# Reordering of the tail of the Vector engine's attention step: value norms, score maximum, routing rank and logit work

A Trainium2 kernel in raw Bass, reviewed for correctness before it was run.

## The reference

~~~python
import numpy as np
import jax
import jax.numpy as jnp
def _softmax(x, axis=-1):
    return jax.nn.softmax(x, axis=axis)
def _gelu(x):
    return jax.nn.gelu(x, approximate=True)
def _silu(x):
    return jax.nn.silu(x)
def _sigmoid(x):
    return jax.nn.sigmoid(x)
def _layernorm(x, axis=-1, eps=1e-05):
    m = jnp.mean(x, axis=axis, keepdims=True)
    v = jnp.var(x, axis=axis, keepdims=True)
    return (x - m) / jnp.sqrt(v + eps)
def _scatter_add(tgt, idx, src, axis=0):
    return tgt.at[idx].add(src)
def _segment_sum(src, seg, n):
    return jax.ops.segment_sum(src, seg, n)
kernel_name = 'mk_perceiver_d1_seqx_r4_e1e522'
def setup_inputs(seed: int=0):
    np.random.seed(seed)
    _w = jnp.asarray
    def _rec_inputs():
        import jax
        import jax.numpy as jnp
        _rk = jax.random.key(seed)
        x = -0.0003929 + 0.9999 * jax.random.normal(jax.random.fold_in(_rk, 1), (64, 64, 256), jnp.float32)
        _lenS = 64 - jax.random.randint(jax.random.fold_in(_rk, 7), (64,), 0, max(1, 64 // 4) + 1, jnp.int32)
        _lenS2 = 256 - jax.random.randint(jax.random.fold_in(_rk, 8), (64,), 0, max(1, 256 // 4) + 1, jnp.int32)
        _ctx_768P = jax.random.normal(jax.random.fold_in(_rk, 11), (64, 16, 192), jnp.float32)
        _ctx_768c = jax.random.dirichlet(jax.random.fold_in(_rk, 511), 0.3 * jnp.ones((16,), jnp.float32), (64, 256))
        _ctx_768t = jnp.einsum('bsk,bkd->bsd', _ctx_768c, _ctx_768P)
        _ctx_768t = _ctx_768t * jax.lax.rsqrt(jnp.mean(jnp.square(_ctx_768t)) + 1e-12) * 0.953939
        ctx_768 = -7.36909e-05 + 0.999899 * (_ctx_768t + 0.3 * jax.random.normal(jax.random.fold_in(_rk, 611), (64, 256, 192), jnp.float32))
        return (x, ctx_768)
    x, ctx_768 = _rec_inputs()
    def _L0_xattn_setup():
        import jax, jax.numpy as jnp
        import numpy as np
        EPS = 1e-08
        key = jax.random.key(seed)
        kv, kt, k1, k2, k3, k4 = jax.random.split(key, 6)
        B, S = (16, 256)
        VD, TD, H = (256, 192, 128)
        visual_features = jax.random.normal(kv, (B, S, VD), dtype=jnp.float32)
        text_features = jax.random.normal(kt, (B, S, TD), dtype=jnp.float32)
        Wv = jax.random.normal(k1, (H, VD), dtype=jnp.float32) * (1.0 / np.sqrt(VD))
        bv = jax.random.normal(k2, (H,), dtype=jnp.float32) * 0.01
        Wt = jax.random.normal(k3, (H, TD), dtype=jnp.float32) * (1.0 / np.sqrt(TD))
        bt = jax.random.normal(k4, (H,), dtype=jnp.float32) * 0.01
        return {'visual_features': visual_features, 'text_features': text_features, 'Wv': Wv, 'bv': bv, 'Wt': Wt, 'bt': bt}
    _L0_xattn_all = _L0_xattn_setup()
    _L0_xattn_in = {k: v for k, v in _L0_xattn_all.items() if k in ('Wv', 'bv', 'Wt', 'bt')}
    del _L0_xattn_all
    def _L0_attn_setup():
        import jax, jax.numpy as jnp
        import numpy as np
        D_MODEL = 256
        NUM_HEADS = 16
        HEAD_DIM = D_MODEL // NUM_HEADS
        B, S = (2, 512)
        EPS = 1e-08
        key = jax.random.key(seed)
        ks = jax.random.split(key, 9)
        sc = 1.0 / np.sqrt(D_MODEL)
        return {'x': jax.random.normal(ks[0], (B, S, D_MODEL), jnp.float32), 'wq': jax.random.normal(ks[1], (D_MODEL, D_MODEL), jnp.float32) * sc, 'bq': jax.random.normal(ks[2], (D_MODEL,), jnp.float32) * 0.01, 'wk': jax.random.normal(ks[3], (D_MODEL, D_MODEL), jnp.float32) * sc, 'bk': jax.random.normal(ks[4], (D_MODEL,), jnp.float32) * 0.01, 'wv': jax.random.normal(ks[5], (D_MODEL, D_MODEL), jnp.float32) * sc, 'bv': jax.random.normal(ks[6], (D_MODEL,), jnp.float32) * 0.01, 'wo': jax.random.normal(ks[7], (D_MODEL, D_MODEL), jnp.float32) * sc, 'bo': jax.random.normal(ks[8], (D_MODEL,), jnp.float32) * 0.01}
    _L0_attn_all = _L0_attn_setup()
    _L0_attn_in = {k: v for k, v in _L0_attn_all.items() if k in ('wq', 'bq', 'wk', 'bk', 'wv', 'bv', 'wo', 'bo')}
    del _L0_attn_all
    def _L0_ffn_setup():
        import jax, jax.numpy as jnp
        import numpy as np
        B, S, D, E, F = (2, 512, 256, 14, 512)
        key = jax.random.key(seed)
        k = jax.random.split(key, 4)
        h = jax.random.normal(k[0], (B, S, D), dtype=jnp.float32)
        router_w = jax.random.normal(k[1], (D, E), dtype=jnp.float32) * 0.02
        w1 = jax.random.uniform(k[2], (E, D, F), dtype=jnp.float32, minval=-1.0, maxval=1.0) * float(np.sqrt(6.0 / D))
        w2 = jax.random.uniform(k[3], (E, F, D), dtype=jnp.float32, minval=-1.0, maxval=1.0) * float(np.sqrt(6.0 / F))
        b1 = jnp.zeros((E, F), dtype=jnp.float32)
        b2 = jnp.zeros((E, D), dtype=jnp.float32)
        return {'h': h, 'router_w': router_w, 'w1': w1, 'b1': b1, 'w2': w2, 'b2': b2}
    _L0_ffn_all = _L0_ffn_setup()
    _L0_ffn_in = {k: v for k, v in _L0_ffn_all.items() if k in ('router_w', 'w1', 'b1', 'w2', 'b2')}
    del _L0_ffn_all
    return {'x': x, 'ctx_768': ctx_768, 'L0_xattn_Wv': _L0_xattn_in['Wv'], 'L0_xattn_bv': _L0_xattn_in['bv'], 'L0_xattn_Wt': _L0_xattn_in['Wt'], 'L0_xattn_bt': _L0_xattn_in['bt'], 'L0_attn_wq': _L0_attn_in['wq'], 'L0_attn_bq': _L0_attn_in['bq'], 'L0_attn_wk': _L0_attn_in['wk'], 'L0_attn_bk': _L0_attn_in['bk'], 'L0_attn_wv': _L0_attn_in['wv'], 'L0_attn_bv': _L0_attn_in['bv'], 'L0_attn_wo': _L0_attn_in['wo'], 'L0_attn_bo': _L0_attn_in['bo'], 'L0_ffn_router_w': _L0_ffn_in['router_w'], 'L0_ffn_w1': _L0_ffn_in['w1'], 'L0_ffn_b1': _L0_ffn_in['b1'], 'L0_ffn_w2': _L0_ffn_in['w2'], 'L0_ffn_b2': _L0_ffn_in['b2']}
def reference(x, ctx_768, L0_xattn_Wv, L0_xattn_bv, L0_xattn_Wt, L0_xattn_bt, L0_attn_wq, L0_attn_bq, L0_attn_wk, L0_attn_bk, L0_attn_wv, L0_attn_bv, L0_attn_wo, L0_attn_bo, L0_ffn_router_w, L0_ffn_w1, L0_ffn_b1, L0_ffn_w2, L0_ffn_b2):
    import jax
    import jax.numpy as jnp
    def _L0_xattn_ref(visual_features, text_features, Wv, bv, Wt, bt):
        import jax, jax.numpy as jnp
        import numpy as np
        EPS = 1e-08
        v = jnp.einsum('bsd,hd->bsh', visual_features, Wv) + bv
        t = jnp.einsum('bsd,hd->bsh', text_features, Wt) + bt
        dots = jnp.einsum('bih,bjh->bij', v, t)
        vn = jnp.linalg.norm(v, axis=-1)
        tn = jnp.linalg.norm(t, axis=-1)
        denom = jnp.maximum(vn[:, :, None] * tn[:, None, :], EPS)
        return dots / denom
    def _L0_attn_ref(x, wq, bq, wk, bk, wv, bv, wo, bo):
        import jax, jax.numpy as jnp
        import numpy as np
        D_MODEL = 256
        NUM_HEADS = 16
        HEAD_DIM = D_MODEL // NUM_HEADS
        B, S = (2, 512)
        EPS = 1e-08
        b, s, d = x.shape
        h, hd = (NUM_HEADS, HEAD_DIM)
        def proj(w, bias):
            return (jnp.einsum('bsd,ed->bse', x, w) + bias).reshape(b, s, h, hd).transpose(0, 2, 1, 3)
        q = proj(wq, bq)
        k = proj(wk, bk)
        v = proj(wv, bv)
        scores = jnp.einsum('bhqd,bhkd->bhqk', q, k) / np.sqrt(hd)
        attn = jax.nn.softmax(scores, axis=-1)
        o = jnp.einsum('bhqk,bhkd->bhqd', attn, v)
        v_norm_sq = jnp.sum(v * v, axis=-1, keepdims=True)
        align = jnp.sum(o * v, axis=-1, keepdims=True) / (v_norm_sq + EPS)
        o = o - align * v
        o = o.transpose(0, 2, 1, 3).reshape(b, s, d)
        return jnp.einsum('bsd,ed->bse', o, wo) + bo
    def _L0_ffn_ref(h, router_w, w1, b1, w2, b2):
        import jax, jax.numpy as jnp
        import numpy as np
        B, S, D, E, F = (2, 512, 256, 14, 512)
        Bb, Ss, Dd = h.shape
        x = h.reshape(-1, Dd)
        logits = x @ router_w
        assignments = jnp.argmax(logits, axis=-1)
        probs = jax.nn.softmax(logits, axis=-1)
        weights = jnp.take_along_axis(probs, assignments[:, None], axis=1)[:, 0]
        hid = jnp.einsum('nd,edf->nef', x, w1) + b1
        hid = jax.nn.gelu(hid, approximate=False)
        all_out = jnp.einsum('nef,efd->ned', hid, w2) + b2
        sel = jnp.take_along_axis(all_out, assignments[:, None, None], axis=1)[:, 0, :]
        moe_out = (sel * weights[:, None]).reshape(Bb, Ss, Dd)
        return moe_out
    x = x + _L0_xattn_ref(_layernorm(x, axis=-1), ctx_768, L0_xattn_Wv, L0_xattn_bv, L0_xattn_Wt, L0_xattn_bt)
    x = x + _L0_attn_ref(_layernorm(x, axis=-1), L0_attn_wq, L0_attn_bq, L0_attn_wk, L0_attn_bk, L0_attn_wv, L0_attn_bv, L0_attn_wo, L0_attn_bo)
    x = x + _L0_ffn_ref(_layernorm(x, axis=-1), L0_ffn_router_w, L0_ffn_w1, L0_ffn_b1, L0_ffn_w2, L0_ffn_b2)
    return x
_drawn_inputs = setup_inputs
def setup_inputs(seed=0):
    import zlib
    import numpy as np
    out = dict(_drawn_inputs(seed))
    spreads = {'L0_ffn_b1': (0.0, 0.68), 'L0_ffn_b2': (0.0, 0.676)}
    factors = {'L0_xattn_bv': 21.271,
     'L0_xattn_bt': 46.176,
     'L0_attn_bq': 8.0,
     'L0_attn_bk': 64.0,
     'L0_attn_bv': 3.406,
     'L0_attn_bo': 2.911}
    for name, (base, spread) in spreads.items():
        noise = np.random.default_rng([zlib.crc32(name.encode()), seed]).standard_normal(out[name].shape)
        drawn = base * np.exp(spread * noise) if base else spread * noise
        out[name] = jnp.asarray(drawn.astype(out[name].dtype))
    for name, factor in factors.items():
        out[name] = (out[name] * factor).astype(out[name].dtype)
    return out
~~~

## The kernel before

This version passed the check below.

Parts that the change does not touch are left out, as marked.

~~~python
from contextlib import ExitStack
import numpy as np
import concourse.bass as bass
from concourse import mybir
F32 = mybir.dt.float32
BF16 = mybir.dt.bfloat16
U32 = mybir.dt.uint32
I32 = mybir.dt.int32
ALU = mybir.AluOpType
ACT = mybir.ActivationFunctionType
AX = mybir.AxisListType
P = 128
B, S, D = 64, 64, 256
SC, DC, H = 256, 192, 128
NH, HD = 16, 16
E, F = 14, 512
NTOK = B * S
NT = NTOK // P
CK = DC // 2
KC = D // P
FC = F // P
HC = P // HD
NPAIR = NH // 2
VW = 2 * (HD + 1)
EW = KC * F + FC * D
NSLOT = NTOK // P + E - 1
REGION = NTOK + P
REC = 264
R_RSTD, R_MEAN, R_VAR, R_PROB, R_TOK = D, D + 1, D + 2, D + 3, D + 4
NOWHERE = 1 << 20
LN_EPS, ATT_EPS, COS_EPS = 1e-5, 1e-8, 1e-8
LO, HI = 8, 28
TURN = 4
def need(engine, semaphore, value, most=None):
    if isinstance(value, int):
        if value <= 0:
            return
        if most is not None:
            value = min(value, most)
    engine.wait_ge(semaphore, value)
# ... lines 41 to 54 left out
def build(nc, x, ctxT, wvT, wtT, xbv, xbt, wqT, wkT, avT, woT, bq, bk, bv, bo, routerT, weights, b1T, b2, out):
    routed = nc.dram_tensor("routed", ((E + 1) * REGION, REC), F32).ap()
    ctx = ExitStack()
    with ctx:
        def sb(name, shape, dtype=F32):
            return ctx.enter_context(nc.sbuf_tensor(name, shape, dtype))
        def sem(name):
            return ctx.enter_context(nc.semaphore(name))
        W = sb("W", [P, E * EW])
# ... lines 64 to 124 left out
        v_swap = sb("v_swap", [P, 2, D])
        vv = sb("vv", [P, D])
        vvsum = sb("vvsum", [P, NH])
        rvv = sb("rvv", [P, 4, NH])
        smax = sb("smax", [P, NH])
        rsum = sb("rsum", [P, NH])
        o_n = sb("o_n", [P, D])
        ov = sb("ov", [P, D])
        dot = sb("dot", [P, NH])
        coef = sb("coef", [P, NH])
        along = sb("along", [P, D])
        o_f = sb("o_f", [P, 2, D])
# ... lines 137 to 140 left out
        x3T = sb("x3T", [P, 2, D])
        rec = sb("rec", [P, 4, REC])
        logit = sb("logit", [P, 2, E])
        top8 = sb("top8", [P, 8])
        arg8 = sb("arg8", [P, 8], U32)
        argf = sb("argf", [P, 2, 1])
        ntop = sb("ntop", [P, 2, 1])
        onehot = sb("onehot", [P, 2, E], BF16)
        earlier = sb("earlier", [P, 2, E], BF16)
        expl = sb("expl", [P, E])
        lsum = sb("lsum", [P, 2, 1])
        ranked = sb("ranked", [P, E])
        rank = sb("rank", [P, 1])
        posf = sb("posf", [P, 1])
        pos = sb("pos", [P, 4, 1], U32)
        counts = sb("counts", [1, E])
        plan_i = sb("plan_i", [1, E], I32)
# ... lines 158 to 166 left out
        psum = ctx.enter_context(nc.psum_tensor("psum", [P, 8 * 512], F32))
        def bank(n, width=512):
            return psum[:, n * 512:n * 512 + width]
        x_in = [sem(f"x_in{n}") for n in range(4)]
        ctx_in = [sem(f"ctx_in{n}") for n in range(4)]
# ... lines 172 to 176 left out
        names = """
# ... lines 178 to 180 left out
            stats_raw stats_ok vareps_ok rstd_ok xn_ok xT_psum xT_ok qk_psum k_ok q_ok
            val_psum val_ok vv_ok vvsum_raw rvv_raw rvv_ok vd_ok s_psum smax_ok centred exp_ok pT_psum pT_ok
            o_psum rsum_ok on_ok ov_ok dot_ok coef_ok along_ok of_ok oT_psum oT_ok wo_psum x3_ok
            bo_added stats3_raw stats3_ok vareps3_ok rstd3_ok x3n_ok x3T_psum x3T_ok l_psum logit_ok
            top_ok arg_ok argf_ok ntop_ok onehot_ok earlier_ok lsum_ok token_ok rank_psum ranked_ok rank_ok
            posf_ok pos_ok count_psum plan plan_ok
            g_token g_xg g_xT_psum g_xT g_h_psum g_h g_hT_psum g_hT g_y_psum g_ysum g_y
        """.split()
# ... lines 189 to 191 left out
        def _(sp):
# ... lines 193 to 213 left out
            def attention_moves(i, k):
                p = k % 2
                if live(i):
                    need(sp, s["s_psum"], i - 1)
                if not isinstance(i, int):
                    half = i - LO
# ... lines 220 to 244 left out
            for e in range(E):
                at = sp.value_load(pad_tab[0:1, e:e + 1], min_val=e * REGION, max_val=e * REGION + NTOK)
                sp.dma_start(routed[bass.ds(at, P), :], pad_rec[:, :]).then_inc(s["pads_out"], 16)
            sp.dma_start(routed[E * REGION:E * REGION + P, :], pad_rec[:, :]).then_inc(s["pads_out"], 16)
            sp.wait_ge(s["pads_out"], 16 * (E + 1))
            for r in range(4):
                sp.wait_ge(rec_out[r], arrivals(NT - 4 + r, r, 4, 16))
            def load_slot(i, k):
                need(sp, y_out[k], arrivals(i - 4, k, 4, 16))
                at = sp.value_load(base_tab[0:1, bass.ds(i, 1)], min_val=0, max_val=E * REGION)
                sp.dma_start(slot_rec[:, k, :], routed[bass.ds(at, P), :]).then_inc(rec_in[k], 16)
            run_steps(sp, load_slot, 0, NSLOT, 8, 40)
# ... lines 257 to 260 left out
        def _(pool):
            for tile, value in ((ident, 0.0), (before16, 1.0), (arena, 0.0), (rec, 0.0), (pad_rec, 0.0)):
                pool.memset(tile[:], value).then_inc(s["zeroed"], 1)
            for tile, value in ((ones, 1.0), (mhalf, -0.5), (eps, LN_EPS), (zero_u, 0), (ones16, 1.0), (earlier, 0.0)):
# ... lines 265 to 273 left out
            pool.iota(slot_no[:, :, :], [[1, NSLOT], [0, E]], base=0, channel_multiplier=0,
                      allow_small_or_imprecise_dtypes=True).then_inc(s["consts_made"], 1)
            pool.iota(region0[:, :], [[REGION, E]], base=0, channel_multiplier=0,
                      allow_small_or_imprecise_dtypes=True).then_inc(s["consts_made"], 1)
            pool.iota(pad_rec[:, R_TOK:R_TOK + 1].bitcast(U32), [[0, 1]], base=NOWHERE, channel_multiplier=0)\
                .then_inc(s["consts_made"], 1)
            pool.wait_ge(s["consts_made"], 13)
            def context_step(i, k):
                t, p = i + 2, k % 2
                if live(t):
                    need(pool, s["a_stats"], t + 1)
                    pool.tensor_tensor(vareps[:, p], mv[:, p, 1:2], eps[:, :], ALU.add).then_inc(s["a_vareps"], 1)
                    need(pool, s["a_vareps"], t + 1)
                    need(pool, s["a_xn"], t - 1)
                    pool.tensor_tensor(rstd[:, p], vareps[:, p], mhalf[:, :], ALU.pow).then_inc(s["a_rstd"], 1)
                u, q = i - 1, (k - 1) % 2
                if live(u):
                    need(pool, s["cos_sbuf"], u + 1)
                    pool.tensor_tensor(rows(u), rows(u), cos[:, q, :], ALU.add).then_inc(s["tok_sum"], 1)
            run_steps(pool, context_step, -2, NT + 1)
            def attention_step(i, k):
                y, w, x, n = i - 3, i - 4, i - 6, i + 2
                if live(x):
                    need(pool, s["pos_ok"], x + 1)
                    need(pool, s["token_ok"], x + 1)
                    need(pool, s["rstd3_ok"], x + 1)
                if live(w):
                    r = (k - 4) % 4
                    need(pool, s["stats3_ok"], w + 1)
                    pool.tensor_tensor(vareps3[:, :], rec[:, r, R_VAR:R_VAR + 1], eps[:, :], ALU.add)\
                        .then_inc(s["vareps3_ok"], 1)
                    pool.tensor_copy(rec[:, r, R_TOK:R_TOK + 1].bitcast(U32), token_ids[:, bass.ds(w, 1)])\
                        .then_inc(s["token_ok"], 1)
                    need(pool, s["vareps3_ok"], w + 1)
                    pool.tensor_tensor(rec[:, r, R_RSTD:R_RSTD + 1], vareps3[:, :], mhalf[:, :], ALU.pow)\
                        .then_inc(s["rstd3_ok"], 1)
                if live(y):
                    need(pool, s["on_ok"], y + 1)
                    pool.tensor_tensor(ov[:, :], o_n[:, :], v_s[:, (k - 3) % 4, :], ALU.mult).then_inc(s["ov_ok"], 1)
                if live(i):
                    need(pool, s["xn_ok"], i + 1)
                    pool.tensor_tensor(rows(i), rows(i), bo_s[:, :], ALU.add).then_inc(s["bo_added"], 1)
                if live(y):
                    need(pool, s["coef_ok"], y + 1)
                    v_y = v_s[:, (k - 3) % 4, :].rearrange("p (h d) -> p h d", h=NH)
                    pool.tensor_tensor(along[:, :].rearrange("p (h d) -> p h d", h=NH), v_y,
                                       coef[:, :].unsqueeze(2).broadcast_to([P, NH, HD]), ALU.mult)\
                        .then_inc(s["along_ok"], 1)
                if live(x):
                    r = (k - 6) % 4
                    pool.indirect_dma_start(out=routed, out_offset=bass.IndirectOffsetOnAxis(ap=pos[:, r, :], axis=0),
                                            in_=rec[:, r, :], in_offset=None).then_inc(rec_out[r], 16)
                if live(i):
                    need(pool, s["val_ok"], i + 1)
                    need(pool, s["vvsum_raw"], i)
                    pool.tensor_tensor(vv[:, :], v_s[:, k % 4, :], v_s[:, k % 4, :], ALU.mult).then_inc(s["vv_ok"], 1)
                if live(n):
                    p = k % 2
                    need(pool, s["stats_ok"], n + 1)
                    pool.tensor_tensor(vareps[:, p], mv[:, p, 1:2], eps[:, :], ALU.add).then_inc(s["vareps_ok"], 1)
                    need(pool, s["vareps_ok"], n + 1)
                    need(pool, s["xn_ok"], n - 1)
                    pool.tensor_tensor(rstd[:, p], vareps[:, p], mhalf[:, :], ALU.pow).then_inc(s["rstd_ok"], 1)
            pool.wait_ge(s["consts_in"], 16 * 10)
            run_steps(pool, attention_step, -2, NT + 6)
            def expert_step(i, k):
                t, r = i + 1, (k + 1) % 4
                if live(i, NSLOT):
                    need(pool, s["g_y"], i + 1)
                    need(pool, s["g_token"], i + 1)
                if live(t, NSLOT):
                    need(pool, rec_in[r], arrivals(t, r, 4, 16))
                    if not isinstance(t, int) or t >= 4:
                        need(pool, y_out[r], arrivals(t - 4, r, 4, 16))
                    pool.tensor_tensor(token_of[:, r, :], slot_rec[:, r, R_TOK:R_TOK + 1].bitcast(U32), zero_u[:, :],
                                       ALU.add).then_inc(s["g_token"], 1)
                if not live(i, NSLOT):
                    return
                pool.indirect_dma_start(
                    out=out, out_offset=bass.IndirectOffsetOnAxis(ap=token_of[:, k, :], axis=0),
                    in_=yout[:, k, :], in_offset=None, bounds_check=NTOK - 1, oob_is_err=False).then_inc(y_out[k], 16)
            run_steps(pool, expert_step, -1, NSLOT, 8, 40)
        @block.vector
        def _(dve):
            dve.wait_ge(s["zeroed"], 5)
            for q in range(2):
                for b in range(2):
                    dve.memset(vd[0:S, q, b, :, HD:HD + 1], 1.0).then_inc(s["vd_ones"], 1)
                    dve.memset(vd[S:P, q, b, :, VW - 1:VW], 1.0).then_inc(s["vd_ones"], 1)
            def context_step(i, k):
                t, n, u = i + 1, i + 2, i - 1
                p, q = (k + 1) % 2, k % 2
                if live(n):
                    need(dve, x_in[(k + 2) % 4], arrivals(n, (k + 2) % 4, 4, 16))
                    need(dve, s["a_vareps"], n - 1)
                    dve.bn_stats(stats[:, q, :], rows(n)).then_inc(s["a_stats_raw"], 1)
                    need(dve, s["a_stats_raw"], n + 1)
                if live(t):
                    need(dve, s["a_rstd"], t + 1)
                    need(dve, s["a_xT_psum"], t - 1)
                    dve.tensor_scalar(xn[:, p, :], rows(t), mv[:, p, 0:1], rstd[:, p], ALU.subtract, ALU.mult)\
                        .then_inc(s["a_xn"], 1)
                if live(n):
                    dve.bn_aggr(mv[:, q, :], stats[:, q, :]).then_inc(s["a_stats"], 1)
                if live(u):
                    need(dve, s["norms_sbuf"], u + 1)
                    dve.reciprocal(rnorm[:, p, :], norm[:, p, :]).then_inc(s["norms_inv"], 1)
                    need(dve, s["norms_inv"], u + 1)
                    need(dve, s["dots_psum"], u + 1)
                    need(dve, s["tok_sum"], u - 1)
                    dve.scalar_tensor_tensor(cos[:, p, :], rnorm[:, p, :], 1.0 / COS_EPS, bank(6 + p, SC),
                                             ALU.min, ALU.mult).then_inc(s["cos_sbuf"], 1)
            run_steps(dve, context_step, -2, NT + 1)
            dve.wait_ge(s["consts_in"], 16 * 10)
            dve.wait_ge(s["consts_made"], 13)
            def attention_step(i, k):
                t, n, u, y, w, z = i + 1, i + 2, i - 1, i - 3, i - 4, i - 5
                r, zp, zr = (k - 4) % 4, (k - 5) % 2, (k - 5) % 4
                o_ps = bank(7, NH * (HD + 1)).rearrange("p (h d) -> p h d", h=NH)
                if live(w):
                    need(dve, s["wo_psum"], w + 1)
                    need(dve, s["bo_added"], w + 1)
                    if not isinstance(w, int) or w >= 4:
                        need(dve, rec_out[r], arrivals(w - 4, r, 4, 16))
                    dve.tensor_tensor(rec[:, r, 0:D], bank(6, D), rows(w), ALU.add).then_inc(s["x3_ok"], 1)
                if live(y):
                    need(dve, s["o_psum"], y + 1)
                    dve.reciprocal(rsum[:, :], o_ps[:, :, HD]).then_inc(s["rsum_ok"], 1)
                if live(w):
                    need(dve, s["x3_ok"], w + 1)
                    dve.bn_stats(stats3[:, :], rec[:, r, 0:D]).then_inc(s["stats3_raw"], 1)
                if live(z):
                    dve.max(top8[:, :], logit[:, zp, :]).then_inc(s["top_ok"], 1)
                if live(w):
                    need(dve, s["stats3_raw"], w + 1)
                if live(z):
                    need(dve, s["top_ok"], z + 1)
                    dve.tensor_scalar(ntop[:, zp, :], top8[:, 0:1], -1.0, None, ALU.mult).then_inc(s["ntop_ok"], 1)
                if live(w):
                    dve.bn_aggr(rec[:, r, R_MEAN:R_MEAN + 2], stats3[:, :]).then_inc(s["stats3_ok"], 1)
                if live(z):
                    dve.max_index(arg8[:, :], top8[:, :], logit[:, zp, :]).then_inc(s["arg_ok"], 1)
                if live(y):
                    need(dve, s["rsum_ok"], y + 1)
                    dve.tensor_tensor(o_n[:, :].rearrange("p (h d) -> p h d", h=NH), o_ps[:, :, 0:HD],
                                      rsum[:, :].unsqueeze(2).broadcast_to([P, NH, HD]), ALU.mult)\
                        .then_inc(s["on_ok"], 1)
                if live(z):
                    need(dve, s["arg_ok"], z + 1)
                    dve.tensor_copy(argf[:, zp, :], arg8[:, 0:1]).then_inc(s["argf_ok"], 1)
                if live(t):
                    p = (k + 1) % 2
                    need(dve, s["rstd_ok"], t + 1)
                    need(dve, s["xT_psum"], t - 1)
                    dve.tensor_scalar(xn[:, p, :], rows(t), mv[:, p, 0:1], rstd[:, p], ALU.subtract, ALU.mult)\
                        .then_inc(s["xn_ok"], 1)
                if live(z):
                    need(dve, s["argf_ok"], z + 1)
                    need(dve, s["rank_psum"], z - 1)
                    dve.tensor_scalar(onehot[:, zp, :], iota_e[:, :], argf[:, zp, :], None, ALU.is_equal)\
                        .then_inc(s["onehot_ok"], 1)
                if live(w):
                    need(dve, s["rstd3_ok"], w + 1)
                    need(dve, s["x3T_psum"], w - 1)
                    dve.tensor_scalar(x3n[:, k % 2, :], rec[:, r, 0:D], rec[:, r, R_MEAN:R_MEAN + 1],
                                      rec[:, r, R_RSTD:R_RSTD + 1], ALU.subtract, ALU.mult).then_inc(s["x3n_ok"], 1)
                if live(z):
                    need(dve, s["onehot_ok"], z + 1)
                    need(dve, s["rank_psum"], z)
                    dve.tensor_tensor(earlier[:, 1 - zp, :], earlier[:, zp, :], onehot[:, zp, :], ALU.add)\
                        .then_inc(s["earlier_ok"], 1)
                if live(y):
                    need(dve, s["ov_ok"], y + 1)
                    dve.tensor_reduce(dot[:, :], ov[:, :].rearrange("p (h d) -> p h d", h=NH), AX.X, ALU.add)\
                        .then_inc(s["dot_ok"], 1)
                    need(dve, s["dot_ok"], y + 1)
                    need(dve, s["rvv_ok"], y + 1)
                    dve.tensor_tensor(coef[:, :], dot[:, :], rvv[:, (k - 3) % 4, :], ALU.mult).then_inc(s["coef_ok"], 1)
                if live(n):
                    q = k % 2
                    need(dve, s["tok_sum"], n + 1)
                    need(dve, s["vareps_ok"], n - 1)
                    dve.bn_stats(stats[:, q, :], rows(n)).then_inc(s["stats_raw"], 1)
                    need(dve, s["stats_raw"], n + 1)
                if live(i):
                    need(dve, s["val_psum"], i + 1)
                    need(dve, s["along_ok"], i - 3)
                    dve.tensor_tensor(v_s[:, k % 4, :], bank(6, D), bv_s[:, :], ALU.add).then_inc(s["val_ok"], 1)
                if live(n):
                    dve.bn_aggr(mv[:, q, :], stats[:, q, :]).then_inc(s["stats_ok"], 1)
                if live(y):
                    need(dve, s["along_ok"], y + 1)
                    need(dve, s["oT_psum"], y - 1)
                    dve.tensor_tensor(o_f[:, (k - 3) % 2, :], o_n[:, :], along[:, :], ALU.subtract).then_inc(s["of_ok"], 1)
                if live(w):
                    need(dve, s["l_psum"], w + 1)
                    need(dve, s["lsum_ok"], w - 1)
                    dve.tensor_copy(logit[:, k % 2, :], bank(6)[:, 352:352 + E]).then_inc(s["logit_ok"], 1)
                if live(z):
                    need(dve, s["rank_psum"], z + 1)
                    dve.tensor_tensor(ranked[:, :], bank(6)[:, 320:320 + E], onehot[:, zp, :], ALU.mult)\
                        .then_inc(s["ranked_ok"], 1)
                if live(u):
                    need(dve, s["vv_ok"], u + 1)
                    dve.tensor_reduce(vvsum[:, :], vv[:, :].rearrange("p (h d) -> p h d", h=NH), AX.X, ALU.add)\
                        .then_inc(s["vvsum_raw"], 1)
                if live(z):
                    need(dve, s["ranked_ok"], z + 1)
                    dve.tensor_reduce(rank[:, :], ranked[:, :], AX.X, ALU.add).then_inc(s["rank_ok"], 1)
                if live(u):
                    need(dve, s["vvsum_raw"], u + 1)
                    dve.tensor_scalar(vvsum[:, :], vvsum[:, :], ATT_EPS, None, ALU.add).then_inc(s["rvv_raw"], 1)
                if live(z):
                    need(dve, s["rank_ok"], z + 1)
                    dve.scalar_tensor_tensor(posf[:, :], argf[:, zp, :], float(REGION), rank[:, :], ALU.mult, ALU.add)\
                        .then_inc(s["posf_ok"], 1)
                if live(u):
                    need(dve, s["rvv_raw"], u + 1)
                    dve.reciprocal(rvv[:, (k - 1) % 4, :], vvsum[:, :]).then_inc(s["rvv_ok"], 1)
                if live(z):
                    need(dve, s["lsum_ok"], z + 1)
                    dve.reciprocal(rec[:, zr, R_PROB:R_PROB + 1], lsum[:, zp, :])
                    need(dve, s["posf_ok"], z + 1)
                    dve.tensor_copy(pos[:, zr, :], posf[:, :]).then_inc(s["pos_ok"], 1)
                s_ps = psum[:, 0:NH * S].rearrange("p (h j) -> p h j", h=NH)
                if live(u):
                    need(dve, s["s_psum"], u + 1)
                    dve.tensor_reduce(smax[:, :], s_ps, AX.X, ALU.max).then_inc(s["smax_ok"], 1)
                if live(w):
                    need(dve, s["logit_ok"], w + 1)
                if live(u):
                    need(dve, s["smax_ok"], u + 1)
                    need(dve, s["pT_psum"], u - 1)
                    dve.tensor_tensor(prob[:, (k - 1) % 2, :].rearrange("p (h j) -> p h j", h=NH), s_ps,
                                      smax[:, :].unsqueeze(2).broadcast_to([P, NH, S]), ALU.subtract)\
                        .then_inc(s["centred"], 1)
            run_steps(dve, attention_step, -2, NT + 5)
            steps = [0]
            def then(instruction):
                steps[0] += 1
                instruction.then_inc(s["plan"], 1)
                dve.wait_ge(s["plan"], steps[0])
            dve.wait_ge(s["count_psum"], 1)
            dve.wait_ge(s["b2_in"], 16)
            then(dve.tensor_copy(counts[:, :], bank(7)[0:1, 384:384 + E]))
            then(dve.tensor_tensor(padf[:, :], counts[:, :], region0[:, :], ALU.add))
            then(dve.tensor_copy(pad_tab[:, :], padf[:, :]))
            then(dve.tensor_scalar(tiles_of[:, :], counts[:, :], float(P - 1), None, ALU.add))
            then(dve.tensor_copy(plan_i[:, :], tiles_of[:, :]))
            then(dve.tensor_scalar(plan_i[:, :], plan_i[:, :], 7, None, ALU.arith_shift_right))
            then(dve.tensor_copy(tiles_of[:, :], plan_i[:, :]))
            then(dve.tensor_copy(ends[:, 0, :], plan_i[:, :]))
            at, reach = 0, 1
            while reach < E:
                then(dve.tensor_copy(ends[:, 1 - at, 0:reach], ends[:, at, 0:reach]))
                then(dve.tensor_tensor(ends[:, 1 - at, reach:E], ends[:, at, reach:E], ends[:, at, 0:E - reach], ALU.add))
                at, reach = 1 - at, 2 * reach
            grid = [1, NSLOT, E]
            then(dve.tensor_tensor(passed[:, :, :], ends[:, at, :].unsqueeze(1).broadcast_to(grid), slot_no[:, :, :],
                                   ALU.is_le))
            then(dve.tensor_reduce(slot_e[:, :], passed[:, :, :], AX.X, ALU.add))
            then(dve.tensor_tensor(started[:, :, :], passed[:, :, :], tiles_of[:, :].unsqueeze(1).broadcast_to(grid),
                                   ALU.mult))
            then(dve.tensor_reduce(slot_s[:, :], started[:, :, :], AX.X, ALU.add))
            then(dve.tensor_tensor(slot_s[:, :], slot_no[:, :, 0], slot_s[:, :], ALU.subtract))
            then(dve.tensor_scalar(slot_s[:, :], slot_s[:, :], float(P), None, ALU.mult))
            then(dve.scalar_tensor_tensor(slot_b[:, :], slot_e[:, :], float(REGION), slot_s[:, :], ALU.mult, ALU.add))
            then(dve.tensor_scalar(slot_b[:, :], slot_b[:, :], float(E * REGION), None, ALU.min))
            then(dve.tensor_scalar(slot_e[:, :], slot_e[:, :], float(E - 1), None, ALU.min))
            then(dve.tensor_copy(expert_tab[:, :], slot_e[:, :]))
            dve.tensor_copy(base_tab[:, :], slot_b[:, :]).then_inc(s["plan_ok"], 1)
            def expert_step(i, k):
                t, u = i + 1, i - 1
                if live(t, NSLOT):
                    r = (k + 1) % 4
                    need(dve, rec_in[r], arrivals(t, r, 4, 16))
                    need(dve, s["g_xT_psum"], t - 1)
                    dve.tensor_scalar(xg[:, r % 2, :], slot_rec[:, r, 0:D], slot_rec[:, r, R_MEAN:R_MEAN + 1],
                                      slot_rec[:, r, R_RSTD:R_RSTD + 1], ALU.subtract, ALU.mult).then_inc(s["g_xg"], 1)
                if live(i, NSLOT):
                    need(dve, s["g_h_psum"], i + 1)
                    need(dve, s["g_hT_psum"], i - 1)
                    dve.tensor_copy(hid[:, k % 2, :], bank(k % 2)).then_inc(s["g_h"], 1)
                if live(u, NSLOT):
                    r = (k - 1) % 4
                    p = r % 2
                    e = dve.value_load(expert_tab[0:1, bass.ds(u, 1)], min_val=0, max_val=E - 1)
                    need(dve, s["g_y_psum"], u + 1)
                    dve.tensor_tensor(ysum[:, p, :], bank(2 + p, D), b2_s[:, bass.ds(e * D, D)], ALU.add)\
                        .then_inc(s["g_ysum"], 1)
                    need(dve, s["g_ysum"], u + 1)
                    if not isinstance(u, int) or u >= 4:
                        need(dve, y_out[r], arrivals(u - 4, r, 4, 16))
                    dve.scalar_tensor_tensor(yout[:, r, :], ysum[:, p, :], slot_rec[:, r, R_PROB:R_PROB + 1],
                                             slot_rec[:, r, 0:D], ALU.mult, ALU.add).then_inc(s["g_y"], 1)
            run_steps(dve, expert_step, -1, NSLOT + 1, 8, 40)
        @block.scalar
        def _(act):
            act.preload_act_table(ACT.Sqrt)
            act.wait_ge(s["a_consts_in"], 64)
            def context_step(i, k):
                t, p, u, q = i, k % 2, i - 1, (k - 1) % 2
                if live(t):
                    need(act, s["a_xT_psum"], t + 1)
                    need(act, s["v_psum"], t - 1)
                    act.activation(xnT[:, p, :], bank(0, D), ACT.Copy).then_inc(s["a_xT"], 1)
                    need(act, s["t_psum"], t + 1)
                    need(act, s["dots_psum"], t - 1)
                    act.activation(tT[:, p, :], bank(2 + p), ACT.Identity, bias=xbt_s[:, 0:1])
                    need(act, s["v_psum"], t + 1)
                    act.activation(vsq[:, p, :], bank(1, P), ACT.Square, bias=xbv_s[:, 0:1])
                    act.activation(vT[:, p, :], bank(1, P), ACT.Identity, bias=xbv_s[:, 0:1]).then_inc(s["v_sbuf"], 1)
                    act.activation(tsq[:, p, :], bank(2 + p), ACT.Square, bias=xbt_s[:, 0:1]).then_inc(s["t_sbuf"], 1)
                if live(u):
                    need(act, s["norms_psum"], u + 1)
                    need(act, s["norms_inv"], u - 1)
                    act.activation(norm[:, q, :], bank(4 + q, SC), ACT.Sqrt).then_inc(s["norms_sbuf"], 1)
                if live(t):
                    need(act, s["vnorm_psum"], t + 1)
                    act.activation(vnorm[:, p, :], bank(1)[:, P:2 * P], ACT.Copy).then_inc(s["vnorm_sbuf"], 1)
            run_steps(act, context_step, 0, NT + 1)
            act.preload_act_table(ACT.Exp)
            act.wait_ge(s["consts_in"], 16 * 10)
            act.wait_ge(s["zeroed"], 5)
            act.wait_ge(s["vd_ones"], 8)
            def attention_step(i, k):
                p, t, u, v, y, w, z = k % 2, i + 1, i - 1, i - 2, i - 3, i - 4, i - 5
                if live(z):
                    zp = (k - 5) % 2
                    need(act, s["ntop_ok"], z + 1)
                    need(act, s["pos_ok"], z - 1)
                    act.activation(expl[:, :], logit[:, zp, :], ACT.Exp, bias=ntop[:, zp, :], accum_out=lsum[:, zp, :])\
                        .then_inc(s["lsum_ok"], 1)
                if live(i):
                    need(act, s["qk_psum"], i + 1)
                    if not isinstance(i, int) or i >= 2:
                        need(act, kd_in[p], arrivals(i - 2, p, 2, 128))
                    for c in range(KC):
                        last = act.activation(kT[:, p, c * P:(c + 1) * P], bank(4)[:, c * P:(c + 1) * P],
                                              ACT.Identity, bias=bk_s[:, c:c + 1])
                    last.then_inc(s["k_ok"], 1)
                if live(w):
                    need(act, s["x3T_psum"], w + 1)
                    need(act, s["l_psum"], w - 1)
                    act.activation(x3T[:, p, :], bank(5, D), ACT.Copy).then_inc(s["x3T_ok"], 1)
                if live(v):
                    need(act, s["pT_psum"], v + 1)
                    need(act, s["o_psum"], v - 1)
                    act.activation(probT[:, p, :], psum[:, 1024:2048], ACT.Copy).then_inc(s["pT_ok"], 1)
                if live(i):
                    need(act, s["s_psum"], i - 1)
                    for c in range(KC):
                        last = act.activation(qT[:, p, c * P:(c + 1) * P], bank(4)[:, (KC + c) * P:(KC + c + 1) * P],
                                              ACT.Identity, bias=bq_s[:, c:c + 1])
                    last.then_inc(s["q_ok"], 1)
                if live(u):
                    q, r = (k - 1) % 2, (k - 1) % 4
                    need(act, swap_in[q], arrivals(u, q, 2, 32))
                    need(act, s["o_psum"], u - 1)
                    def heads(tile, odd):
                        return tile.rearrange("p (n o d) -> p n o d", n=NPAIR, o=2)[:, :, odd]
                    act.activation(vd[0:S, q, 0, :, 0:HD], heads(v_s[0:S, r, :], 0), ACT.Copy)
                    act.activation(vd[S:P, q, 0, :, HD + 1:VW - 1], heads(v_swap[S:P, q, :], 1), ACT.Copy)
                    act.activation(vd[0:S, q, 1, :, 0:HD], heads(v_swap[0:S, q, :], 0), ACT.Copy)
                    act.activation(vd[S:P, q, 1, :, HD + 1:VW - 1], heads(v_s[S:P, r, :], 1), ACT.Copy)\
                        .then_inc(s["vd_ok"], 1)
                if live(y):
                    q = (k - 3) % 2
                    need(act, s["oT_psum"], y + 1)
                    need(act, s["wo_psum"], y - 1)
                    act.activation(oT[:, q, :], bank(5, D), ACT.Copy).then_inc(s["oT_ok"], 1)
                if live(t):
# ... lines 646 to 673 left out
        def _(pe):
# ... lines 675 to 719 left out
            def attention_step(i, k):
# ... lines 721 to 731 left out
                if live(v):
                    need(pe, s["exp_ok"], v + 1)
                    need(pe, s["pT_ok"], v)
                    for n in range(NPAIR):
                        mm = pe.transpose(psum[:, 1024 + n * P:1024 + (n + 1) * P], prob[:, p, n * P:(n + 1) * P],
                                          ident[:, :])
                    mm.then_inc(s["pT_psum"], 1)
# ... lines 739 to 750 left out
                if live(u):
# ... lines 752 to 755 left out
                    for c in range(KC):
                        for b in range(2):
                            h = slice(b * S, (b + 1) * S)
                            mm = pe.matmul(bank(c)[h, :], qT[:, q, c * P + b * S:c * P + (b + 1) * S],
                                           kd[:, q, c, b, :], start=True, stop=True)
                    mm.then_inc(s["s_psum"], 1)
                if live(z):
                    zp = (k - 5) % 2
                    need(pe, s["val_ok"], i + 1, NT)
                    need(pe, s["earlier_ok"], z)
                    need(pe, s["onehot_ok"], z + 1)
                    pe.matmul(bank(6)[:, 320:320 + E], before16[:, :], onehot[:, zp, :], start=True, stop=False)
                    pe.matmul(bank(6)[:, 320:320 + E], ones16[:, :], earlier[:, zp, :], start=False, stop=True)\
                        .then_inc(s["rank_psum"], 1)
                if live(w):
                    need(pe, s["x3T_ok"], w + 1)
# ... lines 772 to 796 left out
                if live(y):
                    need(pe, s["oT_ok"], y + 1)
                    need(pe, s["val_ok"], i + 1, NT)
                    need(pe, s["logit_ok"], w + 1, NT)
                    need(pe, s["ranked_ok"], z + 1, NT)
                    need(pe, s["x3_ok"], y)
                    for d in range(KC):
# ... lines 804 to 807 left out
            pe.wait_ge(s["earlier_ok"], NT)
            pe.wait_ge(s["ranked_ok"], NT)
            pe.matmul(bank(7)[:, 384:384 + E], ones16[:, :], earlier[:, NT % 2, :], start=True, stop=True)\
                .then_inc(s["count_psum"], 1)
# ... lines 812 to 872 left out
def kernel(**inputs):
# ... lines 874 to 877 left out
    args = {n: nc.dram_tensor(n, a.shape, F32, kind="ExternalInput").ap() for n, a in arrays.items()}
    args["out"] = nc.dram_tensor("out", (NTOK, D), F32, kind="ExternalOutput").ap()
# ... lines 880 to 883 left out
~~~

## The change

The change regroups the last third of the Vector engine's `attention_step` so that the attention critical path runs earlier. The value-norm chain and the score maximum for tile `u` come first, then the PSUM reads for routing, then the centring that feeds the exponential. The remaining routing arithmetic (`rank`, `posf`, `R_PROB`, `pos`) moves behind `centred`, where it no longer delays the Scalar and Tensor engines. No instruction, semaphore or buffer is added or removed.

~~~diff
--- before.py
+++ after.py
@@ -464,50 +464,50 @@
                 if live(y):
                     need(dve, s["along_ok"], y + 1)
                     need(dve, s["oT_psum"], y - 1)
                     dve.tensor_tensor(o_f[:, (k - 3) % 2, :], o_n[:, :], along[:, :], ALU.subtract).then_inc(s["of_ok"], 1)
+                if live(u):
+                    need(dve, s["vv_ok"], u + 1)
+                    dve.tensor_reduce(vvsum[:, :], vv[:, :].rearrange("p (h d) -> p h d", h=NH), AX.X, ALU.add)\
+                        .then_inc(s["vvsum_raw"], 1)
+                if live(u):
+                    need(dve, s["vvsum_raw"], u + 1)
+                    dve.tensor_scalar(vvsum[:, :], vvsum[:, :], ATT_EPS, None, ALU.add).then_inc(s["rvv_raw"], 1)
+                if live(u):
+                    need(dve, s["rvv_raw"], u + 1)
+                    dve.reciprocal(rvv[:, (k - 1) % 4, :], vvsum[:, :]).then_inc(s["rvv_ok"], 1)
+                s_ps = psum[:, 0:NH * S].rearrange("p (h j) -> p h j", h=NH)
+                if live(u):
+                    need(dve, s["s_psum"], u + 1)
+                    dve.tensor_reduce(smax[:, :], s_ps, AX.X, ALU.max).then_inc(s["smax_ok"], 1)
+                if live(z):
+                    need(dve, s["rank_psum"], z + 1)
+                    dve.tensor_tensor(ranked[:, :], bank(6)[:, 320:320 + E], onehot[:, zp, :], ALU.mult)\
+                        .then_inc(s["ranked_ok"], 1)
                 if live(w):
                     need(dve, s["l_psum"], w + 1)
                     need(dve, s["lsum_ok"], w - 1)
                     dve.tensor_copy(logit[:, k % 2, :], bank(6)[:, 352:352 + E]).then_inc(s["logit_ok"], 1)
-                if live(z):
-                    need(dve, s["rank_psum"], z + 1)
-                    dve.tensor_tensor(ranked[:, :], bank(6)[:, 320:320 + E], onehot[:, zp, :], ALU.mult)\
-                        .then_inc(s["ranked_ok"], 1)
-                if live(u):
-                    need(dve, s["vv_ok"], u + 1)
-                    dve.tensor_reduce(vvsum[:, :], vv[:, :].rearrange("p (h d) -> p h d", h=NH), AX.X, ALU.add)\
-                        .then_inc(s["vvsum_raw"], 1)
-                if live(z):
-                    need(dve, s["ranked_ok"], z + 1)
-                    dve.tensor_reduce(rank[:, :], ranked[:, :], AX.X, ALU.add).then_inc(s["rank_ok"], 1)
-                if live(u):
-                    need(dve, s["vvsum_raw"], u + 1)
-                    dve.tensor_scalar(vvsum[:, :], vvsum[:, :], ATT_EPS, None, ALU.add).then_inc(s["rvv_raw"], 1)
-                if live(z):
-                    need(dve, s["rank_ok"], z + 1)
-                    dve.scalar_tensor_tensor(posf[:, :], argf[:, zp, :], float(REGION), rank[:, :], ALU.mult, ALU.add)\
-                        .then_inc(s["posf_ok"], 1)
-                if live(u):
-                    need(dve, s["rvv_raw"], u + 1)
-                    dve.reciprocal(rvv[:, (k - 1) % 4, :], vvsum[:, :]).then_inc(s["rvv_ok"], 1)
-                if live(z):
-                    need(dve, s["lsum_ok"], z + 1)
-                    dve.reciprocal(rec[:, zr, R_PROB:R_PROB + 1], lsum[:, zp, :])
-                    need(dve, s["posf_ok"], z + 1)
-                    dve.tensor_copy(pos[:, zr, :], posf[:, :]).then_inc(s["pos_ok"], 1)
-                s_ps = psum[:, 0:NH * S].rearrange("p (h j) -> p h j", h=NH)
-                if live(u):
-                    need(dve, s["s_psum"], u + 1)
-                    dve.tensor_reduce(smax[:, :], s_ps, AX.X, ALU.max).then_inc(s["smax_ok"], 1)
                 if live(w):
                     need(dve, s["logit_ok"], w + 1)
                 if live(u):
                     need(dve, s["smax_ok"], u + 1)
                     need(dve, s["pT_psum"], u - 1)
                     dve.tensor_tensor(prob[:, (k - 1) % 2, :].rearrange("p (h j) -> p h j", h=NH), s_ps,
                                       smax[:, :].unsqueeze(2).broadcast_to([P, NH, S]), ALU.subtract)\
                         .then_inc(s["centred"], 1)
+                if live(z):
+                    need(dve, s["ranked_ok"], z + 1)
+                    dve.tensor_reduce(rank[:, :], ranked[:, :], AX.X, ALU.add).then_inc(s["rank_ok"], 1)
+                if live(z):
+                    need(dve, s["rank_ok"], z + 1)
+                    dve.scalar_tensor_tensor(posf[:, :], argf[:, zp, :], float(REGION), rank[:, :], ALU.mult, ALU.add)\
+                        .then_inc(s["posf_ok"], 1)
+                if live(z):
+                    need(dve, s["lsum_ok"], z + 1)
+                    dve.reciprocal(rec[:, zr, R_PROB:R_PROB + 1], lsum[:, zp, :])
+                    need(dve, s["posf_ok"], z + 1)
+                    dve.tensor_copy(pos[:, zr, :], posf[:, :]).then_inc(s["pos_ok"], 1)
             run_steps(dve, attention_step, -2, NT + 5)
             steps = [0]
             def then(instruction):
                 steps[0] += 1
~~~

## The check

The check is the build for the chip, then a run in the instruction-level simulator with its race detector on. The run must end, and the outputs must be finite and agree with the reference within bounds. The ways it can end:

A. it passes
B. a data race: two accesses to the same memory (SBUF, PSUM or DRAM) that nothing orders, a PSUM bank conflict among them
C. a semaphore race: a wait that different increments can meet, or an increment or clear that is not ordered with a wait and can change what the wait sees
D. deadlock or hang: instructions wait on each other for ever, whether the build finds the cycle, the simulator stops, or the run times out
E. NaN or inf turns up in an output or on the way
F. wrong values: finite, but they differ from the reference by more than the check allows
G. a read of memory that was never written or still holds another tile's data, or an access out of bounds
H. the build refuses the kernel: no space, an operand or instruction that the hardware rules do not allow, or a check of the builder such as low-precision accumulation
I. the chip stops the program with an error

## The review, before the run

The instructions and waits are the same as before. What changed is which wait precedes which access, so the review looks for protections that came from the old position.

**Deadlock.** The Vector engine now waits on `s_psum` (u+1), then `rank_psum` (z+1), then `l_psum` (w+1).
- The Tensor engine issues its blocks in that order: scores under `if live(u)`, rank under `if live(z)`, then the block opening with `need(pe, s["x3T_ok"], w + 1)`.
- Its rank block needs `val_ok`, `earlier_ok` and `onehot_ok`, all incremented above the moved region.
- The Scalar engine's `need(act, s["pos_ok"], z - 1)` asks for a `pos` two tiles back. Pool's `pos_ok` wait for x = i-6 is met in the Vector engine's step i-1.
- No cycle is visible.

**Same-engine dependences.**
- `vvsum`, `rvv`, `smax`, `ranked`, `rank` and `posf` each keep a semaphore wait between producer and consumer.
- `need(dve, s["logit_ok"], w + 1)` still precedes the next step's `dve.max(top8...)`.
- `R_PROB` is still written before the `pos` copy whose `pos_ok` releases the scatter.

**Slots.**
- `logit[:, k % 2]` is guarded by `lsum_ok` at w-1, which covers tile w-2, the slot's last occupant.
- `rec` and `pos` slots are still protected by the `rec_out[r]` wait at x3.
- `rvv` has four slots and is read two steps after it is written.

**Counts.** Each semaphore gets the same increments per trip, from one engine, and the waits are monotone.

**Numerics, shapes, initialisation.** All unchanged.

**PSUM banks 0 and 1.** `smax` and the centring still follow `s_psum`. The next score write belongs to the next step. The early `smax` is safe.

**PSUM bank 6.** This deserves the least trust. The bank holds the value and output projections in columns 0–255, the rank in 320–333 and the router logits in 352–365, on all 128 partitions. The Trainium skill's PSUM page says that a TensorE write and a VectorE read of one bank and quadrant collide even at disjoint columns, and that ordering should be kept per bank.

The kernel follows that rule elsewhere. The Tensor engine waits on `val_ok` before the rank matmul, and on `logit_ok` and `ranked_ok` before the wo matmul, although those columns do not overlap.

In the old order, `need(dve, s["l_psum"], w + 1)` came before both reads of the routing columns. So `ranked` read `bank(6)[:, 320:320 + E]` only after the logit matmuls had finished writing the bank.

In the new order, `ranked` waits only for `rank_psum` at z+1 (plus `s_psum` when u is live). The Tensor engine raises `rank_psum` and then starts the logit matmuls into the same bank once `x3T_ok` is met.

- Nothing orders logit before `ranked`, because the `l_psum` wait now comes after it.
- Nothing orders `ranked` before logit. `x3T_ok` traces back to `x3n_ok`, which the Vector engine raises before `ranked`. The Tensor engine's `ranked_ok` wait comes only in the later wo block.
- The unseen logit lines cannot wait for this step's `ranked_ok`. The old version, where `ranked` followed the `l_psum` wait, would then have deadlocked, and it passed.

Tiles z = i-5 and w = i-4 are both live for i = 5 to NT+3 = 35, so the pair is unordered on 31 steps. For i ≤ 32 the long `smax` reduction usually lets logit finish first. For i = 33 to 35, u is dead and even that delay is gone. A detector that works from ordering would report it on the first such step. One that needs actual overlap in time might miss it.

Values would probably come out right, since the columns are disjoint and clearing accumulate bits leaves data alone. The likely failure is therefore a reported bank race.

A: 0.24
B: 0.68
C: 0.01
D: 0.03
E: 0.005
F: 0.015
G: 0.01
H: 0.005
I: 0.005

Forecast: B.

## The result

The version failed with a data race.

~~~text
PsumBankConflict: PSUM bank conflict (core 0): DVE READ(psum) and the earlier PE WRITE(psum) both use PSUM bank 6, partitions 0-31, and nothing orders them: the earlier instruction is PE instruction #542 and engine DVE is only synchronized with PE instructions through #540. Two engines may not access one 2048-byte PSUM bank within the same 32-partition quadrant at the same time, reads included and whether or not their bytes overlap (here partitions 0-127 on PE and 0-127 on DVE): the bank is one single-ported RAM per partition and the hardware does not arbitrate. On trn2 the NEFF runs to completion and NRT reports TRAINIUM_NC_ERROR_TYPE_PSUM_COLLISION (NRT_EXEC_COMPLETED_WITH_ERR, code 1004), a colliding read can return corrupted data and a colliding Activation or DVE write is mostly dropped; measured for every pairing of a PE write, an Activation read or write and a DVE read or write in one block, clean across quadrants and across banks. Order the two with a semaphore wait, or put them on different banks. (neuron-cc's scheduler fences such pairs, in a pass concourse does not run; Tile serializes the accesses to each PSUM bank.)
Prior Instruction I-6138 :  PE Matmult out=[dt.float32@psum_set+3424:[[4096, 128], [1, 14]]] in=[dt.float32@rt_s_set+14:[[28, 128], [1, 14]], dt.float32@x3T_set+384:[[512, 128], [1, 128]]] start_tensor_calc=False stop_tensor_calc=True tile_size=(128, 128) tile_position=(0, 0)  update:S[l_psum]++1
Current Instruction I-2349 : DVE TensorTensor wait:S[rank_psum]>=1 out=[dt.float32@ranked_set:[[14, 128], [1, 14]]] in=[dt.float32@psum_set+3392:[[4096, 128], [1, 14]], dt.bfloat16@onehot_set:[[28, 128], [1, 14]]] op=AluOpType.mult  update:S[ranked_ok]++1
~~~

## The repair

A later version passed the same check. Against the failing version:

~~~diff
--- before.py
+++ after.py
@@ -475,18 +475,19 @@
                 if live(u):
                     need(dve, s["rvv_raw"], u + 1)
                     dve.reciprocal(rvv[:, (k - 1) % 4, :], vvsum[:, :]).then_inc(s["rvv_ok"], 1)
                 s_ps = psum[:, 0:NH * S].rearrange("p (h j) -> p h j", h=NH)
                 if live(u):
                     need(dve, s["s_psum"], u + 1)
                     dve.tensor_reduce(smax[:, :], s_ps, AX.X, ALU.max).then_inc(s["smax_ok"], 1)
                 if live(z):
                     need(dve, s["rank_psum"], z + 1)
+                    need(dve, s["l_psum"], w + 1, NT)
                     dve.tensor_tensor(ranked[:, :], bank(6)[:, 320:320 + E], onehot[:, zp, :], ALU.mult)\
                         .then_inc(s["ranked_ok"], 1)
                 if live(w):
                     need(dve, s["l_psum"], w + 1)
                     need(dve, s["lsum_ok"], w - 1)
                     dve.tensor_copy(logit[:, k % 2, :], bank(6)[:, 352:352 + E]).then_inc(s["logit_ok"], 1)
                 if live(w):
                     need(dve, s["logit_ok"], w + 1)
                 if live(u):
~~~

## Why

**The fault.** In `attention_step` on the Vector engine, the change moved `ranked` ahead of the logit copy. Before, the order was the `logit` block with `need(dve, s["l_psum"], w + 1)`, then the `ranked` block. After, `ranked` has only `need(dve, s["rank_psum"], z + 1)` of its own, and the `l_psum` wait follows it. `ranked` reads bank 6 at columns 320–333, and the router logits are written to the same bank at columns 352–365. The old position of the `l_psum` wait was what kept the two apart, although it was written for the logit copy.

**Matching the message.** Bank 6 starts at 6 × 512 = 3072. The read at `psum_set+3392` is 3072 + 320, the operand of `ranked`. The write at `psum_set+3424` is 3072 + 352, the logit columns. The reader carries `wait:S[rank_psum]>=1`, so z + 1 = 1, z = 0, i = 5 and w = 1. This is the first trip in which both `live(z)` and `live(w)` hold. The writer carries `update:S[l_psum]++1`, and its `x3T_set+384` is slot 1 (256) plus the second chunk (128). That fits tile w = 1, which the Scalar engine writes to `x3T[:, p, :]` with p = 1.

**The order of events at i = 5.**
- The Tensor engine issues the two rank matmuls, and the second raises `rank_psum`.
- It then needs `x3T_ok`, which descends from `x3n_ok`. The Vector engine raises `x3n_ok` well before `ranked`.
- It issues the logit matmuls, of which the reported one ends the group (`start_tensor_calc=False stop_tensor_calc=True`).
- The Vector engine reaches `ranked` knowing only that the rank matmuls are done.

The message's "only synchronized with PE instructions through #540" fits #540 being the second rank matmul and #541 and #542 the two logit matmuls. That numbering is inferred, since the logit lines are left out.

No edge runs the other way either. The `ranked_ok` wait stands in the Tensor engine's later block, under `if live(y)`, which protects the bank from the output projection and not from the logits.

**The repair.** One line does it: `need(dve, s["l_psum"], w + 1, NT)`, placed before `ranked`. The last logit matmul raises `l_psum`, so the read now follows every logit write of that step. The next block that shows waits for bank 6, under `if live(y)`, waits on `ranked_ok` and `logit_ok`. This is a real order between the engines, and it cures the fault rather than hiding it.

The cap `NT` matters on the last trip, i = NT + 4. There w + 1 = NT + 1, while tiles 0 to NT − 1 raise `l_psum` only NT times, so an uncapped wait would never be met (not run). The `l_psum` wait inside the logit block remains; it is still the one that serves i = 4, where `live(w)` holds and `live(z)` does not.

The moves of the `vvsum`/`rvv` chain, of `smax`, and of `rank`, `posf`, `R_PROB` and `pos` have nothing to do with it. The repaired version keeps all of them and passes.

**Not settled.** The report says that nothing orders the pair; it does not show that the two overlapped in simulated time. Only this one report is printed, so nothing is known of later trips of the failing version or of its output values.

## On a chip

It could do harm on a chip, though none was run: the Trainium skill's PSUM page says a TensorE write and a VectorE read of one bank and quadrant collide even at disjoint columns, the run then ends with status 1004, and the colliding read can return wrong data. By the code, a wrong `ranked` would pass through `rank` and `posf` into `pos`, so a token's record could be scattered to the wrong row. Whether the two accesses meet in time on silicon is not shown.

## The review in hindsight

The review named the fault and its place. The deciding step was to ask what the old position had guaranteed: "In the old order, `need(dve, s["l_psum"], w + 1)` came before both reads of the routing columns." It then tried both directions of order. The deadlock argument closed the one path that the left-out logit lines could have held: a Tensor engine wait on this step's `ranked_ok` would have hung the old version. Its count of i = 5 as the first live trip agrees with `wait:S[rank_psum]>=1`.

One sentence needs a limit. "Values would probably come out right, since the columns are disjoint and clearing accumulate bits leaves data alone" considers only the columns and the accumulate bits. The same PSUM page it relied on says that accesses collide whatever the columns and that colliding reads mostly get wrong data, so the sentence does not hold for a chip on which the two meet in time.

The doubt about a detector that "needs actual overlap in time" kept 0.24 on a pass. The report's stated ground is that nothing orders the two, and it came on the first live trip.

## What to carry to other kernels

When instructions of one engine are reordered, list for each moved access the waits it used to stand behind, including waits written for a neighbouring instruction, and check which of them still come first. For PSUM, do this per bank and 32-partition quadrant and not per column range, because unordered accesses by two engines to disjoint columns of one bank and quadrant still conflict. When such a wait is added back in a pipelined loop, cap it at the final count for the trips where the producer's tile no longer exists.
